# Relational graph convolution, then a normalized top-two mixture-of-experts feed-forward layer

A Trainium2 kernel in raw Bass, and a series of changes to it. Each change is traced through the code, then its result is given.

The kernel first packs the edges, normalizes `x` and, inside `nc.Fori(0, rounds)`, builds adjacency windows and adds relation messages into `p_agg` and from there into `agg_sb`. It then routes each token to two of 16 experts and runs `n` tiles of 128 tokens, where `n` is `NX` plus the number of overflow tiles, through gate, up and down products. Each fp32 operand of these products is split by the scalar engine into a high part and by the vector engine into a low part, and the tensor engine adds three products in PSUM. The sync engine reloads the weight stages, gpsimd gathers tokens, and results go through `y_sb` to `y_dram` before a final weighted sum. Each engine runs its own program, and counting semaphores such as `done`, `split_lo`, `silu_ready` and `hid_ready` order them, with thresholds that grow with the tile index `e`.

## The inputs

The reference program's inputs, by name, type and shape:

~~~text
x: float32 [625, 512]
src: int32 [10625]
dst: int32 [10625]
edge_type_8: int32 [10625]
L0_gnn_W_self: float32 [512, 512]
L0_gnn_b_self: float32 [512]
L0_gnn_W_rel: float32 [16, 512, 512]
L0_gnn_b_rel: float32 [16, 512]
L0_ffn_router_w: float32 [16, 512]
L0_ffn_gate_w: float32 [16, 512, 1024]
L0_ffn_up_w: float32 [16, 512, 1024]
L0_ffn_down_w: float32 [16, 1024, 512]
~~~

## The kernel

This version passes the check below. Parts that the changes do not touch are left out, as marked.

~~~python
from contextlib import ExitStack
import concourse.bass as bass
from concourse import mybir
F32 = mybir.dt.float32
F32R = mybir.dt.float32r
F16 = mybir.dt.float16
I32 = mybir.dt.int32
U32 = mybir.dt.uint32
ALU = mybir.AluOpType
ACT = mybir.ActivationFunctionType
AX = mybir.AxisListType
P = 128
N, D = 625, 512
TP, T = 125, 5
KC = D // P
R = 8
E = 10625
EP, EC = 125, 85
WIN = 16
NW = 40
NPAD = NW * WIN
CH = 3
CAP = CH * P
ROUNDS = -(-E // CAP)
EDGES = 87 * P
KEY = 1024
NX, F = 16, 1024
SLOTS = T * P
FC = F // P
MAXOV = (2 * N - NX) // P
TILES = NX + MAXOV
B_SELF = 32
LN_EPS = 1e-5
def build(nc, x, src, dst, edge_type, w_self, b_self, w_rel, b_rel, router_w, gate_w, up_w, down_w, out):
    ctx = ExitStack()
    with ctx:
        def sb(name, shape, dt, c=ctx):
            return c.enter_context(nc.sbuf_tensor(name, shape, dt))
        def ps(name, shape, dt, c):
            return c.enter_context(nc.psum_tensor(name, shape, dt))
        def sem(name):
            return ctx.enter_context(nc.semaphore(name))
        edges_dram = nc.dram_tensor("edges_dram", [EDGES, 2], F32).ap()
        ln2_dram = nc.dram_tensor("ln2_dram", [N, D], F32).ap()
        y_dram = nc.dram_tensor("y_dram", [TILES * P, D], F32).ap()
# ... lines 46 to 103 left out
        def link(name, engine, instruction):
            steps_done[name] += 1
            instruction.then_inc(chain[name], 1)
            engine.wait_ge(chain[name], steps_done[name])
        def normalize(dve, xs, xn, nth):
            v = nc.vector
            for t in range(T):
# ... lines 111 to 114 left out
            link("dve", dve, i)
            v.tensor_scalar(rstd[:], meanvar[:, :, 1], LN_EPS, None, ALU.add).then_inc(var_ready, 1)
            dve.wait_ge(root_ready, nth + 1)
            link("dve", dve, v.reciprocal(rstd[:], rstd[:]))
            for t in range(T):
                v.tensor_scalar(xn[:, t], xs[:, t], meanvar[:, t, 0:1], rstd[:, t:t + 1],
                                ALU.subtract, ALU.mult).then_inc(ln_ready, 1)
        def roots(act, nth):
            act.wait_ge(var_ready, nth + 1)
            nc.scalar.activation(rstd[:], rstd[:], ACT.Sqrt).then_inc(root_ready, 1)
        with ExitStack() as g:
# ... lines 126 to 136 left out
            def load_first(sp, slot, signal):
                sp.dma_start(w_nat[:, slot], (w_self if slot else w_rel[R]).rearrange("(c p) d -> p c d", p=P)).then_inc(signal, 16)
            with ExitStack() as f:
# ... lines 140 to 161 left out
                def token_columns(a, t):
                    return a[:, :, t * TP:(t + 1) * TP]
                def turned(t):
                    return p_t[:, t, 0:KC * TP].rearrange("p (c n) -> p c n", c=KC)
                block = f.enter_context(nc.Block())
                @block.sync
                def _(sp):
                    sp.dma_start(e_src[:], src.rearrange("(p c) -> p c", p=EP)).then_inc(edge_loaded, 16)
                    sp.dma_start(e_type[:], edge_type.rearrange("(p c) -> p c", p=EP)).then_inc(edge_loaded, 16)
                    sp.wait_ge(consts_ready, 1)
                    sp.dma_start(e_dst[0:EP - 1, :], bass.AP(dst.tensor, 0, [[EC, EP - 1], [1, EC + 1]])).then_inc(edge_loaded, 16)
                    sp.dma_start(e_dst[EP - 1:EP, 0:EC], dst[(EP - 1) * EC:E].rearrange("(a b) -> a b", a=1)).then_inc(edge_loaded, 16)
                    sp.dma_start(x_sb[:], x.rearrange("(t p) d -> p t d", p=TP)).then_inc(x_loaded, 16)
                    sp.dma_start(router_sb[:], router_w).then_inc(small_loaded, 16)
                    sp.dma_start(bias[0:2 * R], b_rel).then_inc(small_loaded, 16)
                    sp.dma_start(bias[B_SELF:B_SELF + 1], b_self.rearrange("(a d) -> a d", a=1)).then_inc(small_loaded, 16)
                    load_first(sp, 1, first_w_loaded)
                    load_first(sp, 0, first_w_loaded)
                    sp.wait_ge(edges_packed, 1)
                    sp.wait_ge(consts_ready, 5)
                    sp.dma_start(edges_dram[0:E, :].rearrange("(p c) k -> p (c k)", p=EP),
                                 e_pack[:].rearrange("p c k -> p (c k)")).then_inc(edges_stored, 16)
                    sp.dma_start(edges_dram[E:EDGES, :].rearrange("(p c) k -> p (c k)", p=7),
                                 e_pad[:].rearrange("p c k -> p (c k)")).then_inc(edges_stored, 16)
                    sp.wait_ge(route_consts, 1)
                    sp.dma_start(y_dram[NX * P:TILES * P, :].rearrange("(c p) d -> p c d", p=P),
                                 zero_rows[:].unsqueeze(1).to_broadcast([P, MAXOV, D])).then_inc(later_cleared, 16)
                    for i in range(2):
                        sp.dma_start(stage_gate[:, 2 * i:2 * i + 2], gate_w[0].rearrange("(c p) f -> p c f", p=P)[:, 2 * i:2 * i + 2]
                                     ).then_inc(loaded["g"][i], 16)
                    sp.wait_ge(edges_stored, 32)
                    sp.wait_ge(later_cleared, 16)
                    sp.wait_ge(small_loaded, 48)
                    sp.wait_ge(first_w_loaded, 32)
                @block.gpsimd
                def _(pool):
                    nc.gpsimd.memset(e_dst[:], 1 << 20).then_inc(consts_ready, 1)
                    nc.gpsimd.iota(iota_i[:], [[1, NPAD]], base=0, channel_multiplier=0).then_inc(consts_ready, 1)
                    nc.gpsimd.memset(ones[:], 1.0).then_inc(consts_ready, 1)
                    pool.wait_ge(consts_ready, 3)
                    nc.gpsimd.affine_select(out=ident[:], in_=ones[:], compare_op=ALU.is_equal, fill=0.0, base=0,
                                            pattern=[[-1, P]], channel_multiplier=1).then_inc(consts_ready, 1)
                    nc.gpsimd.memset(e_pad[:], -1.0).then_inc(consts_ready, 1)
                    nc.gpsimd.memset(zero_rows[:], 0.0).then_inc(route_consts, 1)
                    nc.gpsimd.memset(agg_sb[:], 0.0)
                    nc.gpsimd.memset(first[:], 1.0)
                    nc.gpsimd.affine_select(out=before[:], in_=ones[0:TP, 0:TP], compare_op=ALU.is_gt, fill=0.0, base=0,
                                            pattern=[[1, TP]], channel_multiplier=-1)
                    nc.gpsimd.tensor_copy(ones16[:], ones[0:TP, 0:TP])
                    nc.gpsimd.iota(token_id_i[:], [[TP, T]], base=0, channel_multiplier=1)
                    link("pool", pool, nc.gpsimd.iota(expert_iota_i[:], [[1, NX]], base=0, channel_multiplier=0))
                    nc.gpsimd.tensor_copy(token_id[:], token_id_i[:])
                    nc.gpsimd.tensor_copy(expert_iota[:], expert_iota_i[:])
                    pool.wait_ge(consts_ready, 5)
                    nc.gpsimd.tensor_copy(slot_iota[:], iota_i[0:TP, 0:P])
                @block.vector
                def _(dve):
                    v = nc.vector
                    dve.wait_ge(edge_loaded, 64)
                    dve.wait_ge(consts_ready, 2)
                    v.tensor_scalar(e_win[:], e_dst[:, 0:EC], 4, None, ALU.arith_shift_right)
                    v.tensor_scalar(e_in[:], e_dst[:, 0:EC], WIN - 1, None, ALU.bitwise_and)
                    v.tensor_copy(iota_row[:], iota_i[:])
                    v.tensor_scalar(win_key[:], iota_i[:, 0:NW], float(KEY), None, ALU.mult)
                    v.tensor_copy(e_pack[:, :, 1], e_src[:])
                    v.tensor_tensor(below[:, 0, :], e_dst[:, 0:EC], e_dst[:, 1:EC + 1], ALU.is_gt)
                    link("dve", dve, v.tensor_copy(win_f[:], iota_i[0:EP, 0:NW + 1]))
                    v.tensor_copy(e_winf[:], e_win[:])
                    v.tensor_reduce(counts[:, NW + 1:NW + 2], below[:, 0, :], AX.X, ALU.add)
                    link("dve", dve, v.scalar_tensor_tensor(e_key[:], e_type[:], float(WIN), e_in[:], ALU.mult, ALU.add))
                    v.scalar_tensor_tensor(e_pack[:, :, 0], e_winf[:], float(KEY), e_key[:], ALU.mult, ALU.add).then_inc(edges_packed, 1)
                    link("dve", dve, v.tensor_tensor(below[:], e_winf[:].unsqueeze(1).to_broadcast([EP, NW + 1, EC]),
                                                    win_f[:].unsqueeze(2).to_broadcast([EP, NW + 1, EC]), ALU.is_lt))
                    v.tensor_reduce(counts[:, 0:NW + 1], below[:], AX.X, ALU.add).then_inc(count_ready, 1)
                    dve.wait_ge(x_loaded, 16)
                    normalize(dve, x_sb, xn, 0)
                    dve.wait_ge(count_full, 1)
                    link("dve", dve, v.tensor_copy(crow[:], p_count[0:1, 0:NW + 2]))
                    link("dve", dve, v.tensor_tensor(cdiff[:], crow[:, 1:NW + 1], crow[:, 0:NW], ALU.subtract))
                    link("dve", dve, v.tensor_reduce(flags[:, 0:1], cdiff[:], AX.X, ALU.max))
                    link("dve", dve, v.tensor_scalar(flags[:, 1:2], flags[:, 0:1], float(CAP), None, ALU.is_gt))
                    link("dve", dve, v.tensor_tensor(flags[:, 2:3], flags[:, 1:2], crow[:, NW + 1:NW + 2], ALU.add))
                    link("dve", dve, v.tensor_scalar(flags[:, 3:4], flags[:, 2:3], 0.0, None, ALU.is_equal))
                    v.tensor_scalar(offs[:, 0:NW], crow[:, 0:NW], flags[:, 3:4], None, ALU.mult)
                    v.tensor_scalar(offs[:, NW:NW + 1], flags[:, 3:4], float(1 - ROUNDS), float(ROUNDS), ALU.mult, ALU.add)
                    for t in range(T):
                        dve.wait_ge(tr_hi, t + 1)
                        v.tensor_tensor(token_columns(xt_lo, t), turned(t), token_columns(xt_hi, t).bitcast(F32),
                                        ALU.subtract)
                @block.scalar
                def _(act):
                    s = nc.scalar
                    roots(act, 0)
                    act.wait_ge(consts_ready, 4)
                    s.copy(ident16[:], ident[:])
                    for t in range(T):
                        act.wait_ge(tr_full, t + 1)
                        s.copy(token_columns(xt_hi, t), turned(t)).then_inc(tr_hi, 1)
                @block.tensor
                def _(pe):
                    m = nc.tensor
                    pe.wait_ge(count_ready, 1)
                    pe.wait_ge(consts_ready, 4)
                    m.matmul(p_count[0:1, 0:NW + 2], ones[0:EP, 0:1], counts[:], start=True, stop=True).then_inc(count_full, 1)
                    for t in range(T):
                        pe.wait_ge(ln_ready, t + 1)
                        for dc in range(KC):
                            i = m.transpose(p_t[:, t, dc * TP:(dc + 1) * TP], xn[:, t, dc * P:(dc + 1) * P], ident[0:TP, 0:TP])
                        i.then_inc(tr_full, 1)
            with ExitStack() as f:
# ... lines 272 to 288 left out
                with nc.Fori(0, rounds):
                    with nc.Block() as block:
                        @block.sync
                        def _(sp):
                            def w_load(slot, m, signal):
                                sp.dma_start(w_nat[:, slot], w_rel[m].rearrange("(c p) d -> p c d", p=P)
                                             if isinstance(m, int) else
                                             w_rel[bass.ds(m, 1)].rearrange("a (c p) d -> p (a c) d", p=P)).then_inc(signal, 16)
                            def window(q, k):
                                at = sp.value_load(offs[0:1, bass.ds(4 * q + k, 1)], min_val=0, max_val=EDGES - CAP)
                                sp.dma_start(win_edges[:, k], edges_dram[bass.ds(at, CAP), :].rearrange("(p c) k -> p c k", c=CH)
                                             ).then_inc(win_loaded[k], 16)
                            for k in range(4):
                                window(0, k)
                            sp.wait_ge(t_full, KC)
                            w_load(1, 0, wb_loaded)
                            with sp.Fori(1, NW // 4) as q:
                                for k in range(4):
                                    sp.wait_ge(onehot_ready, 4 * q + k - 3)
                                    window(q, k)
                            with sp.Fori(0, R - 1) as r:
                                sp.wait_ge(t_full, 13 * r + 8)
                                w_load(0, r + R + 1, wa_loaded)
                                sp.wait_ge(t_full, 13 * r + 15)
                                w_load(1, r + 1, wb_loaded)
                            sp.wait_ge(t_full, 13 * (R - 1) + 8)
                            load_first(sp, 0, next_w_loaded)
                            sp.wait_ge(t_full, 13 * (R - 1) + 15)
                            load_first(sp, 1, next_w_loaded)
                            sp.wait_ge(next_w_loaded, 32)
                        @block.vector
                        def _(dve):
# ... lines 321 to 332 left out
                            def w_low(slot, dc, hi, bank=p_tr[:]):
                                dve.wait_ge(wt_hi, hi)
                                v.tensor_tensor(wt_lo_sb[:, slot, dc], bank, wt_hi_sb[:, slot, dc].bitcast(F32),
                                                ALU.subtract).then_inc(wt_lo, 1)
                            def h_low(n, hi):
                                dve.wait_ge(h_hi, hi)
                                v.tensor_tensor(h_lo_sb[:, n % 2], p_h[0:TP, n % 2], h_hi_sb[:, n % 2].bitcast(F32),
                                                ALU.subtract).then_inc(h_lo, 1)
# ... lines 341 to 356 left out
                            v.tensor_scalar(offs[:, 0:NW], offs[:, 0:NW], float(CAP), None, ALU.add)
                            def steps(r, last):
                                for n in range(2 * T):
                                    if n < 2 * T - 1 or not last:
                                        h_low(n + 1, 10 * r + n + 2)
                                    if n < KC:
                                        w_low(1, n, 8 * r + 8 + n + 1)
                                    if n >= T and n < T + KC and not last:
                                        w_low(0, n - T, 8 * r + 12 + n - T + 1)
                            with dve.Fori(0, R - 1) as r:
                                steps(r, False)
                            steps(R - 1, True)
                            dve.wait_ge(deg_full, 1)
                            v.tensor_copy(degree_t[:, 0:4 * TP], p_tr[0:2 * R, 0:4 * TP])
                            v.tensor_copy(degree_t[:, 4 * TP:N], p_h[0:2 * R, 0, 0:TP]).then_inc(deg_copied, 1)
                            for t in range(T):
                                dve.wait_ge(agg_full, t + 1)
                                v.tensor_tensor(agg_sb[:, t], agg_sb[:, t], p_agg[0:TP, t], ALU.add).then_inc(agg_added, 1)
                            v.memset(first[:], 0.0)
                        @block.scalar
                        def _(act):
                            s = nc.scalar
                            def w_high(slot, dc, full, bank=p_tr[:]):
                                act.wait_ge(t_full, full)
                                s.copy(wt_hi_sb[:, slot, dc], bank).then_inc(wt_hi, 1)
                            def h_high(n, full):
                                act.wait_ge(h_full, full)
                                s.copy(h_hi_sb[:, n % 2], p_h[0:TP, n % 2]).then_inc(h_hi, 1)
                            def a_direct(r, st):
                                s.activation(lhs_a[:, st], a16[:, st, r, 0:N] if isinstance(r, int) else a16[:, st, bass.ds(r, 1), 0:N].rearrange("p a n -> p (a n)"),
                                             ACT.Copy, accum_out=degree[:, st, bass.ds(r, 1)]).then_inc(a_ready, 1)
                            def a_turned(r, dt, full):
                                act.wait_ge(t_full, full)
                                s.activation(lhs_at[:, dt].rearrange("p (t n) -> p t n", t=T), p_tr16[:, :, 0:TP], ACT.Copy,
                                             accum_out=degree[:, dt, bass.ds(r + R, 1)]).then_inc(at_ready, 1)
                            def store_counts(q, k):
                                act.wait_ge(a_full, 4 * q + k + 1)
# ... lines 394 to 411 left out
                            for st in range(T):
                                a_direct(0, st)
                            def steps(r, last):
                                base = 13 * r + 8
                                g = 0
# ... lines 417 to 430 left out
                            with act.Fori(0, R - 1) as r:
                                steps(r, False)
                            steps(R - 1, True)
                        @block.tensor
                        def _(pe):
# ... lines 436 to 438 left out
                                    i = m.transpose(bank[:, oc * P:(oc + 1) * P], w_nat[:, slot, oc, dc * P:(dc + 1) * P], ident[:])
                                i.then_inc(t_full, 1)
                            def a_turn(r, dt):
                                for st in range(T):
                                    i = m.transpose(p_tr16[:, st, 0:TP],
                                                    a16[:, st, bass.ds(r, 1), dt * TP:(dt + 1) * TP].rearrange("p a n -> p (a n)"),
                                                    ident16[0:TP, 0:TP])
                                i.then_inc(t_full, 1)
                            def split_product(o, slot, t, dc, start, stop):
                                at = slice(t * TP, (t + 1) * TP)
                                m.matmul(o, xt_hi[:, dc, at], wt_hi_sb[:, slot, dc], start=start, stop=False)
                                m.matmul(o, xt_hi[:, dc, at], wt_lo_sb[:, slot, dc], start=False, stop=False)
                                return m.matmul(o, xt_lo[:, dc, at], wt_hi_sb[:, slot, dc], start=False, stop=stop)
                            def h_product(n):
                                for dc in range(KC):
                                    i = split_product(p_h[0:TP, n % 2], (n // T) % 2, n % T, dc, start=(dc == 0), stop=(dc == KC - 1))
                                i.then_inc(h_full, 1)
                            def add_messages(n):
                                lhs = lhs_a if n < T else lhs_at
                                for t in range(T):
                                    w = lhs[:, n % T, t * TP:(t + 1) * TP]
                                    m.matmul(p_agg[0:TP, t], w, h_hi_sb[:, n % 2], start=False, stop=False)
                                    i = m.matmul(p_agg[0:TP, t], w, h_lo_sb[:, n % 2], start=False, stop=False)
                            def window(q, k):
                                pe.wait_ge(onehot_ready, 4 * q + k + 1)
                                if not (isinstance(q, int) and q == 0 and k < 2):
                                    pe.wait_ge(a_stored, 4 * q + k - 1)
                                for st in range(T):
# ... lines 467 to 498 left out
                            for t in range(T):
                                m.matmul(p_agg[0:TP, t], zero_row[:, 0:TP], zero_row[:], start=True, stop=False)
                            def steps(r, last):
                                for n in range(2 * T):
                                    if n < 2 * T - 1 or not last:
# ... lines 504 to 544 left out
                            for t in range(T):
                                m.matmul(p_agg[0:TP, t], degree_t[:, t * TP:(t + 1) * TP], bias[0:2 * R],
                                         start=False, stop=True).then_inc(agg_full, 1)
                    nc.all_engine_barrier(sems_to_clear=round_sems)
        w_dram = {"g": gate_w, "u": up_w, "d": down_w}
        with ExitStack() as g:
# ... lines 551 to 601 left out
            with ExitStack() as f:
# ... lines 603 to 614 left out
                def _(sp):
                    def load(k, e, i):
                        sp.dma_start(half(stage[k], k, i), w_piece(k, e, i)).then_inc(loaded[k][i], 16)
                    load("u", 0, 0)
                    load("u", 0, 1)
                    sp.wait_ge(ln_ready, 2 * T)
                    sp.dma_start(ln2_dram.rearrange("(t p) d -> p t d", p=TP), xn2[:]).then_inc(ln2_stored, 16)
                    load("d", 0, 0)
                    load("d", 0, 1)
                    def reload(k, e, expert):
                        for i in range(2):
                            sp.wait_ge(split_lo[k], 2 * e - 1 + i)
                            load(k, expert, i)
                    def listed(e):
                        return sp.value_load(tile_expert[0:1, bass.ds(e, 1)], min_val=0, max_val=NX - 1)
                    reload("g", 1, 1)
                    reload("u", 1, 1)
                    reload("g", 2, 2)
                    reload("u", 2, 2)
                    sp.wait_ge(list_ready, 1)
                    n = sp.value_load(later_tiles[:], min_val=0, max_val=MAXOV) + NX
                    with sp.Fori(1, n - 2) as e:
                        reload("d", e, listed(e))
                        reload("g", e + 2, listed(e + 2))
                        reload("u", e + 2, listed(e + 2))
                    reload("d", n - 2, listed(n - 2))
                    reload("d", n - 1, listed(n - 1))
                @block.gpsimd
                def _(pool):
                    q = nc.gpsimd
                    def gather(e, at):
                        q.tensor_copy(column[:], slot_token[:, bass.ds(at, 1)]).then_inc(column_copied, 1)
                        pool.wait_ge(column_copied, e + 1)
                        pool.sem_inc(column_waited, 1)
                        q.indirect_dma_start(tokens[:], None, ln2_dram, bass.IndirectOffsetOnAxis(ap=column[:].bitcast(U32), axis=0)
                                             ).then_inc(tokens_loaded, 16)
                    pool.wait_ge(ln2_stored, 16)
                    pool.wait_ge(slots_ready, 1)
                    gather(0, 0)
                    pool.wait_ge(xt_full, 1)
                    gather(1, 1)
                    pool.wait_ge(list_ready, 1)
                    n = pool.value_load(later_tiles[:], min_val=0, max_val=MAXOV) + NX
                    with pool.Fori(2, n) as e:
                        pool.wait_ge(xt_full, e)
                        gather(e, pool.value_load(tile_column[0:1, bass.ds(e, 1)], min_val=0, max_val=T * NX - 1))
                @block.vector
                def _(dve):
# ... lines 663 to 666 left out
                    normalize(dve, x_sb, xn2, 1)
                    def low(k, e, i):
                        dve.wait_ge(split_hi[k], 2 * e + i + 1)
                        v.tensor_tensor(half(w_lo[k][:], k, i), half(stage[k], k, i), half(w_hi[k][:], k, i).bitcast(F32),
                                        ALU.subtract).then_inc(split_lo[k], 1)
                    def x_low(e):
                        dve.wait_ge(xt_hi_ready, e + 1)
                        v.tensor_tensor(xs_lo[:].rearrange("p c n -> p (c n)"), p_x[:], xs_hi[:].rearrange("p c n -> p (c n)").bitcast(F32),
                                        ALU.subtract).then_inc(xt_lo_ready, 1)
                    def hidden(e):
                        dve.wait_ge(done["u"], e + 1)
                        for i in range(2):
                            dve.wait_ge(silu_ready, 2 * e + i + 1)
                            v.tensor_tensor(hid[:, i * 512:(i + 1) * 512], silu[:, i * 512:(i + 1) * 512], p_up[:, i * 512:(i + 1) * 512],
                                            ALU.mult).then_inc(hid_ready, 1)
                    def h_low(e):
                        for i in range(2):
                            dve.wait_ge(ht_hi_ready, 2 * e + i + 1)
                            v.tensor_tensor(hs_lo[:, 4 * i:4 * i + 4].rearrange("p c n -> p (c n)"), p_ht[:, i * 512:(i + 1) * 512],
                                            hs_hi[:, 4 * i:4 * i + 4].rearrange("p c n -> p (c n)").bitcast(F32),
                                            ALU.subtract).then_inc(ht_lo_ready, 1)
# ... lines 688 to 694 left out
                    def wide(a):
                        return a.unsqueeze(2).to_broadcast([TP, T, NX])
# ... lines 697 to 740 left out
                    ends = cum[0:1, 0].unsqueeze(1).to_broadcast([1, MAXOV, NX])
                    nth = expert_iota[0:1, 0:MAXOV].unsqueeze(2).to_broadcast([1, MAXOV, NX])
                    link("dve", dve, v.tensor_tensor(le[:, 0], ends, nth, ALU.is_le))
                    link("dve", dve, v.tensor_tensor(le[:, 1], le[:, 0], ends, ALU.mult))
                    v.tensor_reduce(over_f[:, 0], le[:, 0], AX.X, ALU.add)
                    link("dve", dve, v.tensor_reduce(over_f[:, 1], le[:, 1], AX.X, ALU.max))
                    v.tensor_scalar(over_f[:, 0], over_f[:, 0], float(NX - 1), None, ALU.min)
                    link("dve", dve, v.tensor_tensor(over_f[:, 2], expert_iota[0:1, 0:MAXOV], over_f[:, 1], ALU.subtract))
                    link("dve", dve, v.tensor_scalar(over_f[:, 2], over_f[:, 2], 1.0, float(T - 1), ALU.add, ALU.min))
                    v.tensor_copy(tile_expert[:, 0:NX], expert_iota[0:1])
                    v.tensor_copy(tile_column[:, 0:NX], expert_iota[0:1])
                    v.tensor_copy(tile_expert[:, NX:TILES], over_f[:, 0])
                    v.scalar_tensor_tensor(tile_column[:, NX:TILES], over_f[:, 2], float(NX), over_f[:, 0], ALU.mult, ALU.add)
                    v.tensor_copy(later_tiles[:], cum[0:1, 0, NX - 1:NX]).then_inc(list_ready, 1)
                    dve.wait_ge(list_ready, 1)
                    dve.wait_ge(exp_ready, 1)
                    link("dve", dve, v.tensor_scalar(best[:, 0], gap[:], 1.0, None, ALU.add))
                    link("dve", dve, v.reciprocal(weight[:, 0], best[:, 0]))
                    v.tensor_tensor(weight[:, 1], weight[:, 0], gap[:], ALU.mult)
                    link("dve", dve, v.tensor_tensor(n_extra, cum[:, 0], n_extra, ALU.subtract))
                    for c in range(2):
                        i = v.tensor_tensor(picked[:, c], hot[:, c], n_extra.unsqueeze(1).to_broadcast([TP, T, NX]), ALU.mult)
                    link("dve", dve, i)
                    link("dve", dve, v.tensor_reduce(later[:], picked[:], AX.X, ALU.add))
                    link("dve", dve, v.tensor_tensor(later[:], later[:], nth_tile[:], ALU.add))
                    link("dve", dve, v.scalar_tensor_tensor(later[:], later[:], float(NX - 1), choice[:], ALU.add, ALU.subtract))
                    link("dve", dve, v.scalar_tensor_tensor(later[:], nth_tile[:], 0.0, later[:], ALU.is_gt, ALU.mult))
                    link("dve", dve, v.tensor_tensor(later[:], later[:], choice[:], ALU.add))
                    v.scalar_tensor_tensor(y_at[:].rearrange("p (c t) -> p c t", c=2), later[:], float(P), step[:], ALU.mult, ALU.add)
                    def next_inputs(e):
                        low("g", e, 0)
                        low("g", e, 1)
                        x_low(e)
                    def down_inputs(e):
                        h_low(e)
                        low("d", e, 0)
                        low("d", e, 1)
                    def body(e):
                        down_inputs(e - 1)
                        next_inputs(e + 1)
                        hidden(e)
                        low("u", e + 1, 0)
                        low("u", e + 1, 1)
                    n = dve.value_load(later_tiles[:], min_val=0, max_val=MAXOV) + NX
                    next_inputs(1)
                    hidden(0)
                    low("u", 1, 0)
                    low("u", 1, 1)
                    with dve.Fori(1, n - 1) as e:
                        body(e)
                    down_inputs(n - 2)
                    hidden(n - 1)
                    down_inputs(n - 1)
                @block.scalar
                def _(act):
                    s = nc.scalar
                    def high(k, e, i):
                        act.wait_ge(loaded[k][i], 16 * e + 16)
                        s.copy(half(w_hi[k][:], k, i), half(stage[k], k, i)).then_inc(split_hi[k], 1)
                    def x_high(e):
                        act.wait_ge(xt_full, e + 1)
                        s.copy(xs_hi[:].rearrange("p c n -> p (c n)"), p_x[:]).then_inc(xt_hi_ready, 1)
                    def silus(e):
                        act.wait_ge(done["g"], e + 1)
                        if not (isinstance(e, int) and e == 0):
                            act.wait_ge(hid_ready, 2 * e)
                        for i in range(2):
                            s.activation(silu[:, i * 512:(i + 1) * 512], p_gate[:, i * 512:(i + 1) * 512], ACT.Silu).then_inc(silu_ready, 1)
                    def h_high(e):
                        for i in range(2):
                            act.wait_ge(ht_full, 2 * e + i + 1)
                            s.copy(hs_hi[:, 4 * i:4 * i + 4].rearrange("p c n -> p (c n)"), p_ht[:, i * 512:(i + 1) * 512]).then_inc(ht_hi_ready, 1)
                    def y_copy(e, first):
                        act.wait_ge(done["d"], e + 1)
                        if not first:
                            act.wait_ge(y_stored, 16 * e)
                        s.copy(y_sb[:], p_y[:]).then_inc(y_copied, 1)
                        act.wait_ge(y_copied, e + 1)
                        act.dma_start(y_dram[bass.ds(e * P, P), :], y_sb[:]).then_inc(y_stored, 16)
                    high("g", 0, 0)
                    high("g", 0, 1)
                    roots(act, 1)
                    for t in range(T):
                        act.wait_ge(x2_full, t + 1)
                        s.copy(xt2[:, t % 2].rearrange("p c n -> p (c n)"), p_t[t % 2]).then_inc(x2_copied, 1)
                    high("u", 0, 0)
                    high("u", 0, 1)
                    act.wait_ge(slots_full, 1)
                    s.copy(slot_token[:], p_slots).then_inc(slots_ready, 1)
                    act.wait_ge(gap_ready, 1)
                    s.activation(gap[:], gap[:], ACT.Exp).then_inc(exp_ready, 1)
                    x_high(0)
                    def next_inputs(e):
                        act.wait_ge(done["g"], e)
                        high("g", e, 0)
                        high("g", e, 1)
                        silus(e - 1)
                        x_high(e)
                        act.wait_ge(done["u"], e)
                        high("u", e, 0)
                        high("u", e, 1)
                    def body(e, nth):
                        h_high(e - 1)
                        if nth != 1:
                            y_copy(e - 2, nth == 2)
                        high("d", e - 1, 0)
                        high("d", e - 1, 1)
                        next_inputs(e + 1)
                    next_inputs(1)
                    act.wait_ge(list_ready, 1)
                    n = act.value_load(later_tiles[:], min_val=0, max_val=MAXOV) + NX
                    body(1, 1)
                    body(2, 2)
                    with act.Fori(3, n - 1) as e:
                        body(e, None)
                    h_high(n - 2)
                    y_copy(n - 3, False)
                    high("d", n - 2, 0)
                    high("d", n - 2, 1)
                    silus(n - 1)
                    h_high(n - 1)
                    y_copy(n - 2, False)
                    high("d", n - 1, 0)
                    high("d", n - 1, 1)
                    y_copy(n - 1, False)
                    act.wait_ge(y_stored, 16 * n)
                    act.sem_inc(all_stored, 1)
                @block.tensor
                def _(pe):
                    m = nc.tensor
                    for dc in range(KC):
# ... lines 872 to 895 left out
                    i.then_inc(slots_full, 1)
                    def wide_product(k, e, into):
                        for c in range(KC):
                            if c % 2 == 0:
                                pe.wait_ge(split_lo[k], 2 * e + c // 2 + 1)
                            for x_part, w_part in ((xs_hi, w_hi), (xs_hi, w_lo), (xs_lo, w_hi)):
                                for h in range(2):
                                    i = m.matmul(into[:, h * 512:(h + 1) * 512], x_part[:, c], w_part[k][:, c, h * 512:(h + 1) * 512],
                                                 start=(c == 0 and x_part is xs_hi and w_part is w_hi),
                                                 stop=(c == KC - 1 and x_part is xs_lo))
                        i.then_inc(done[k], 1)
                    def turn_tokens(e):
                        pe.wait_ge(tokens_loaded, 16 * e + 16)
                        for c in range(KC):
                            i = m.transpose(p_x[:, c * P:(c + 1) * P], tokens[:, c * P:(c + 1) * P], ident[:])
                        i.then_inc(xt_full, 1)
                    def turn_hidden(e):
                        for h in range(2):
                            pe.wait_ge(hid_ready, 2 * e + h + 1)
                            for c in range(4 * h, 4 * h + 4):
                                i = m.transpose(p_ht[:, c * P:(c + 1) * P], hid[:, c * P:(c + 1) * P], ident[:])
                            i.then_inc(ht_full, 1)
                    def down(e, first):
                        if not first:
                            pe.wait_ge(y_copied, e)
                        for c in range(FC):
                            if c % 4 == 0:
                                pe.wait_ge(ht_lo_ready, 2 * e + c // 4 + 1)
                                pe.wait_ge(split_lo["d"], 2 * e + c // 4 + 1)
                            m.matmul(p_y[:], hs_hi[:, c], w_hi["d"][:, c], start=(c == 0), stop=False)
                            m.matmul(p_y[:], hs_hi[:, c], w_lo["d"][:, c], start=False, stop=False)
                            i = m.matmul(p_y[:], hs_lo[:, c], w_hi["d"][:, c], start=False, stop=(c == FC - 1))
                        i.then_inc(done["d"], 1)
                    def body(e, nth, last):
                        if nth != 0:
                            turn_hidden(e - 1)
                            pe.wait_ge(silu_ready, 2 * e)
                        pe.wait_ge(xt_lo_ready, e + 1)
                        wide_product("g", e, p_gate)
                        wide_product("u", e, p_up)
                        if not last:
                            turn_tokens(e + 1)
                        if nth != 0:
                            down(e - 1, nth == 1)
                    turn_tokens(0)
                    body(0, 0, False)
                    body(1, 1, False)
                    pe.wait_ge(list_ready, 1)
                    n = pe.value_load(later_tiles[:], min_val=0, max_val=MAXOV) + NX
                    with pe.Fori(2, n - 1) as e:
                        body(e, None, False)
                    body(n - 1, None, True)
                    turn_hidden(n - 1)
                    down(n - 1, False)
            with ExitStack() as f:
                rows = [stage["g"].rearrange("p c f -> p (c f)")[0:TP, 0:T * D].rearrange("p (t d) -> p t d", t=T),
                        stage["u"].rearrange("p c f -> p (c f)")[0:TP, 0:T * D].rearrange("p (t d) -> p t d", t=T)]
                block = f.enter_context(nc.Block())
                @block.gpsimd
                def _(pool):
                    for t in range(T):
                        for c, signal in enumerate((first_loaded, second_loaded)):
                            nc.gpsimd.indirect_dma_start(rows[c][:, t], None, y_dram,
                                                         bass.IndirectOffsetOnAxis(ap=y_at[:, c * T + t:c * T + t + 1].bitcast(U32), axis=0)
                                                         ).then_inc(signal[t], 16)
                @block.vector
                def _(dve):
                    v = nc.vector
                    for t in range(T):
                        dve.wait_ge(first_loaded[t], 16)
                        link("dve", dve, v.scalar_tensor_tensor(x_sb[:, t], rows[0][:, t], weight[:, 0, t:t + 1], x_sb[:, t], ALU.mult, ALU.add))
                        dve.wait_ge(second_loaded[t], 16)
                        v.scalar_tensor_tensor(x_sb[:, t], rows[1][:, t], weight[:, 1, t:t + 1], x_sb[:, t], ALU.mult, ALU.add).then_inc(combined, 1)
                @block.sync
                def _(sp):
                    for t in range(T):
                        sp.wait_ge(combined, t + 1)
                        sp.dma_start(out[t * TP:(t + 1) * TP, :], x_sb[:, t]).then_inc(out_stored, 16)
                    sp.wait_ge(out_stored, 16 * T)
NAMES = ["x", "src", "dst", "edge_type_8", "L0_gnn_W_self", "L0_gnn_b_self", "L0_gnn_W_rel", "L0_gnn_b_rel",
         "L0_ffn_router_w", "L0_ffn_gate_w", "L0_ffn_up_w", "L0_ffn_down_w"]
def kernel(**inputs):
# ... lines 978 to 982 left out
    args = [nc.dram_tensor(n, a.shape, mybir.dt.from_np(a.dtype), kind="ExternalInput").ap() for n, a in arrays.items()]
    out = nc.dram_tensor("out", (N, D), F32, kind="ExternalOutput").ap()
# ... lines 985 to 988 left out
~~~

## The check

Each version is built for the chip and then run in the instruction-level simulator with its race detector on. The run must end, and the outputs must be finite and agree with the reference within bounds. A version can fail by a data race (a PSUM bank conflict among them), a semaphore race, a deadlock, NaN or inf, wrong values, a read of memory that it has not written, or a refusal by the build. The simulator fills memory that was never written with NaN and refuses most reads of bytes that still belong to an earlier tile.

## Change 1, to the kernel above

~~~diff
--- before.py
+++ after.py
@@ -802,8 +802,6 @@
                         s.copy(xs_hi[:].rearrange("p c n -> p (c n)"), p_x[:]).then_inc(xt_hi_ready, 1)
                     def silus(e):
                         act.wait_ge(done["g"], e + 1)
-                        if not (isinstance(e, int) and e == 0):
-                            act.wait_ge(hid_ready, 2 * e)
                         for i in range(2):
                             s.activation(silu[:, i * 512:(i + 1) * 512], p_gate[:, i * 512:(i + 1) * 512], ACT.Silu).then_inc(silu_ready, 1)
                     def h_high(e):
~~~

The change removes from `silus` the wait on `hid_ready` at `2 * e`, so that only `done["g"]` at `e + 1` stands before the two Silu activations. Two things are to be checked: whether `done["g"]` at `e + 1` implies that `hidden(e - 1)` has finished reading `silu`, and whether `p_gate` keeps its product until both activations of `silus(e)` have read it.

`silu` is written by the two activations of `silus(e)` and read by the two `tensor_tensor` instructions of `hidden(e - 1)`. Each of those adds 1 to `hid_ready`, so the count is 2e once both reads are over. On the tensor engine every `body` with `nth != 0` begins with `turn_hidden(e - 1)`, whose waits `2 * e + h + 1` come to 2e - 1 and 2e. Only then does it issue `wide_product("g", e, p_gate)`, whose last matmul raises `done["g"]` to e + 1. `nth` is 0 for tile 0 alone, and the removed test skipped that tile too. So `done["g"]` at `e + 1` already implies `hid_ready` at 2e.

`p_gate` is written next by the gate product of tile e + 1. That `body` first waits `pe.wait_ge(silu_ready, 2 * e)` with its own index, which is 2e + 2. Each `silus` call adds 2, so the count needs both activations of `silus(e)`; for tile 0 the threshold is 2. The product stays in place until both have read it.

Verdict: it passes the check.

Result: the version passed the check.

## Change 2, to the kernel above

~~~diff
--- before.py
+++ after.py
@@ -926,25 +926,26 @@
                             m.matmul(p_y[:], hs_hi[:, c], w_lo["d"][:, c], start=False, stop=False)
                             i = m.matmul(p_y[:], hs_lo[:, c], w_hi["d"][:, c], start=False, stop=(c == FC - 1))
                         i.then_inc(done["d"], 1)
-                    def body(e, nth, last):
-                        if nth != 0:
-                            turn_hidden(e - 1)
-                            pe.wait_ge(silu_ready, 2 * e)
+                    turn_tokens(0)
+                    pe.wait_ge(xt_lo_ready, 1)
+                    wide_product("g", 0, p_gate)
+                    wide_product("u", 0, p_up)
+                    turn_tokens(1)
+                    def body(e, first, last):
                         pe.wait_ge(xt_lo_ready, e + 1)
+                        pe.wait_ge(silu_ready, 2 * e)
                         wide_product("g", e, p_gate)
+                        turn_hidden(e - 1)
                         wide_product("u", e, p_up)
                         if not last:
                             turn_tokens(e + 1)
-                        if nth != 0:
-                            down(e - 1, nth == 1)
-                    turn_tokens(0)
-                    body(0, 0, False)
-                    body(1, 1, False)
+                        down(e - 1, first)
                     pe.wait_ge(list_ready, 1)
                     n = pe.value_load(later_tiles[:], min_val=0, max_val=MAXOV) + NX
+                    body(1, True, False)
                     with pe.Fori(2, n - 1) as e:
-                        body(e, None, False)
-                    body(n - 1, None, True)
+                        body(e, False, False)
+                    body(n - 1, False, True)
                     turn_hidden(n - 1)
                     down(n - 1, False)
             with ExitStack() as f:
~~~

The change moves `turn_hidden(e - 1)` between the gate and up products in the tensor engine's loop, peels off expert 0, and reads `n` before `body(1, True, False)`. Two things are to be checked: whether the new order leaves no cycle of waits with the scalar and vector engines, and whether `p_up` and `p_ht` are overwritten only after their last readers have finished.

The old `body(1, 1, False)` began with `turn_hidden(0)`, which needs `hidden(0)`, and the new one begins by waiting for `x_low(1)`; the vector engine raises `list_ready` before both. Reading `n` first therefore holds back nothing. In `body(e, first, last)` the gate product, `turn_hidden(e - 1)` and the up product need `silus(e - 1)`, `x_low(e)`, `hidden(e - 1)` and the split halves of e. The scalar engine issues its share in `next_inputs(e)`, ahead of `h_high(e - 1)`; the vector engine issues its share ahead of `h_low(e - 1)`. These steps wait for `done["g"]` and `done["u"]` at e and `xt_full` at e + 1, all from the preceding tensor body or the peeled expert 0. `down(e - 1, first)` then needs `h_low(e - 1)`, the `d` halves and `y_copy(e - 2)`, all served by steps already issued.

`p_up` is read by `hidden(e - 1)`, which brings `hid_ready` to 2e. `turn_hidden(e - 1)` waits for 2e and stands before `wide_product("u", e, p_up)`.

`p_ht` is read by `h_high(e - 2)` and then `h_low(e - 2)`, which brings `ht_lo_ready` to 2e - 2. `down(e - 2, ...)` waits for that count before `turn_hidden(e - 1)` is issued.

Verdict: it passes the check.

Result: the version passed the check.

## Change 3, on top of change 2

~~~diff
--- before.py
+++ after.py
@@ -630,13 +630,13 @@
                     reload("g", 1, 1)
                     reload("u", 1, 1)
                     reload("g", 2, 2)
-                    reload("u", 2, 2)
                     sp.wait_ge(list_ready, 1)
                     n = sp.value_load(later_tiles[:], min_val=0, max_val=MAXOV) + NX
                     with sp.Fori(1, n - 2) as e:
+                        reload("u", e + 1, listed(e + 1))
                         reload("d", e, listed(e))
                         reload("g", e + 2, listed(e + 2))
-                        reload("u", e + 2, listed(e + 2))
+                    reload("u", n - 1, listed(n - 1))
                     reload("d", n - 2, listed(n - 2))
                     reload("d", n - 1, listed(n - 1))
                 @block.gpsimd
@@ -753,6 +753,9 @@
                     v.scalar_tensor_tensor(tile_column[:, NX:TILES], over_f[:, 2], float(NX), over_f[:, 0], ALU.mult, ALU.add)
                     v.tensor_copy(later_tiles[:], cum[0:1, 0, NX - 1:NX]).then_inc(list_ready, 1)
                     dve.wait_ge(list_ready, 1)
+                    low("g", 1, 0)
+                    low("g", 1, 1)
+                    x_low(1)
                     dve.wait_ge(exp_ready, 1)
                     link("dve", dve, v.tensor_scalar(best[:, 0], gap[:], 1.0, None, ALU.add))
                     link("dve", dve, v.reciprocal(weight[:, 0], best[:, 0]))
@@ -767,30 +770,26 @@
                     link("dve", dve, v.scalar_tensor_tensor(later[:], nth_tile[:], 0.0, later[:], ALU.is_gt, ALU.mult))
                     link("dve", dve, v.tensor_tensor(later[:], later[:], choice[:], ALU.add))
                     v.scalar_tensor_tensor(y_at[:].rearrange("p (c t) -> p c t", c=2), later[:], float(P), step[:], ALU.mult, ALU.add)
-                    def next_inputs(e):
-                        low("g", e, 0)
-                        low("g", e, 1)
-                        x_low(e)
-                    def down_inputs(e):
-                        h_low(e)
-                        low("d", e, 0)
-                        low("d", e, 1)
-                    def body(e):
-                        down_inputs(e - 1)
-                        next_inputs(e + 1)
-                        hidden(e)
-                        low("u", e + 1, 0)
-                        low("u", e + 1, 1)
+                    def body(e, last):
+                        hidden(e - 1)
+                        low("u", e, 0)
+                        low("u", e, 1)
+                        h_low(e - 1)
+                        low("d", e - 1, 0)
+                        low("d", e - 1, 1)
+                        if not last:
+                            low("g", e + 1, 0)
+                            low("g", e + 1, 1)
+                            x_low(e + 1)
                     n = dve.value_load(later_tiles[:], min_val=0, max_val=MAXOV) + NX
-                    next_inputs(1)
-                    hidden(0)
-                    low("u", 1, 0)
-                    low("u", 1, 1)
-                    with dve.Fori(1, n - 1) as e:
-                        body(e)
-                    down_inputs(n - 2)
+                    body(1, False)
+                    with dve.Fori(2, n - 1) as e:
+                        body(e, False)
+                    body(n - 1, True)
                     hidden(n - 1)
-                    down_inputs(n - 1)
+                    h_low(n - 1)
+                    low("d", n - 1, 0)
+                    low("d", n - 1, 1)
                 @block.scalar
                 def _(act):
                     s = nc.scalar
@@ -802,8 +801,6 @@
                         s.copy(xs_hi[:].rearrange("p c n -> p (c n)"), p_x[:]).then_inc(xt_hi_ready, 1)
                     def silus(e):
                         act.wait_ge(done["g"], e + 1)
-                        if not (isinstance(e, int) and e == 0):
-                            act.wait_ge(hid_ready, 2 * e)
                         for i in range(2):
                             s.activation(silu[:, i * 512:(i + 1) * 512], p_gate[:, i * 512:(i + 1) * 512], ACT.Silu).then_inc(silu_ready, 1)
                     def h_high(e):
@@ -830,36 +827,37 @@
                     act.wait_ge(gap_ready, 1)
                     s.activation(gap[:], gap[:], ACT.Exp).then_inc(exp_ready, 1)
                     x_high(0)
-                    def next_inputs(e):
-                        act.wait_ge(done["g"], e)
-                        high("g", e, 0)
-                        high("g", e, 1)
-                        silus(e - 1)
-                        x_high(e)
+                    silus(0)
+                    high("g", 1, 0)
+                    high("g", 1, 1)
+                    x_high(1)
+                    def body(e, nth, last):
+                        if nth != 1:
+                            y_copy(e - 2, nth == 2)
                         act.wait_ge(done["u"], e)
                         high("u", e, 0)
                         high("u", e, 1)
-                    def body(e, nth):
+                        act.wait_ge(hid_ready, 2 * e)
+                        silus(e)
                         h_high(e - 1)
                         if nth != 1:
-                            y_copy(e - 2, nth == 2)
+                            act.wait_ge(done["d"], e - 1)
                         high("d", e - 1, 0)
                         high("d", e - 1, 1)
-                        next_inputs(e + 1)
-                    next_inputs(1)
+                        if not last:
+                            act.wait_ge(done["g"], e + 1)
+                            high("g", e + 1, 0)
+                            high("g", e + 1, 1)
+                            x_high(e + 1)
                     act.wait_ge(list_ready, 1)
                     n = act.value_load(later_tiles[:], min_val=0, max_val=MAXOV) + NX
-                    body(1, 1)
-                    body(2, 2)
+                    body(1, 1, False)
+                    body(2, 2, False)
                     with act.Fori(3, n - 1) as e:
-                        body(e, None)
-                    h_high(n - 2)
-                    y_copy(n - 3, False)
-                    high("d", n - 2, 0)
-                    high("d", n - 2, 1)
-                    silus(n - 1)
+                        body(e, None, False)
+                    body(n - 1, None, True)
+                    y_copy(n - 2, False)
                     h_high(n - 1)
-                    y_copy(n - 2, False)
                     high("d", n - 1, 0)
                     high("d", n - 1, 1)
                     y_copy(n - 1, False)
~~~

The change reorders the weight reloads, the vector engine's loop and the scalar engine's loop, and moves the `hid_ready` wait from `silus` into `body`. Two things are to be checked: whether each engine's new order lets every wait be met by work that the others reach first, and whether `w_hi["d"]`, `hid` and `silu` are rewritten only after their last readers have finished.

For e of 2 or more the scalar `body(e, ...)` opens on `done["d"]` at e - 1 and `done["u"]` at e, both from the tensor `body(e - 1)`; `body(1, 1, False)` opens on `done["u"]` at 1, from the peeled expert 0. `hid_ready` at 2e comes from `hidden(e - 1)`, first in the vector `body(e)`, which needs `silus(e - 1)`. `silus(e)` needs the gate product of e, whose `high("g", e, ...)` and `x_high(e)` closed the scalar round before or, for e of 1, stand before `body(1, 1, False)`. `low("u", e, ...)` follows `high("u", e, ...)`, so the up product and `turn_tokens(e + 1)` bring `xt_full` to e + 2 for `x_high(e + 1)`. The reloads of `u` e, `d` e - 1 and `g` e + 1 wait for low parts of the vector `body(e - 1)`. The moved `x_low(1)` precedes the wait on `exp_ready`, which the scalar engine raises before `x_high(0)`.

`w_hi["d"]` is last read by `down(e - 2)`, and `act.wait_ge(done["d"], e - 1)` precedes `high("d", e - 1, 0)`; before the last write `y_copy(n - 2, False)` waits for n - 1. `hid` is read by `turn_hidden(e - 1)`, issued before the up product of e, and `hidden(e)` waits for `done["u"]` at e + 1. The Trainium skill's page "TensorE: Matmul & The Clock Gate" states that matmuls complete in program order. `silu` is guarded by `hid_ready` at 2e.

Verdict: it passes the check.

Result: the version passed the check.

## Change 4, on top of change 3

~~~diff
--- before.py
+++ after.py
@@ -183,12 +183,12 @@
                                  e_pack[:].rearrange("p c k -> p (c k)")).then_inc(edges_stored, 16)
                     sp.dma_start(edges_dram[E:EDGES, :].rearrange("(p c) k -> p (c k)", p=7),
                                  e_pad[:].rearrange("p c k -> p (c k)")).then_inc(edges_stored, 16)
+                    for i in range(2):
+                        sp.dma_start(stage_gate[:, 2 * i:2 * i + 2], gate_w[0].rearrange("(c p) f -> p c f", p=P)[:, 2 * i:2 * i + 2]
+                                     ).then_inc(loaded["g"][i], 16)
                     sp.wait_ge(route_consts, 1)
                     sp.dma_start(y_dram[NX * P:TILES * P, :].rearrange("(c p) d -> p c d", p=P),
                                  zero_rows[:].unsqueeze(1).to_broadcast([P, MAXOV, D])).then_inc(later_cleared, 16)
-                    for i in range(2):
-                        sp.dma_start(stage_gate[:, 2 * i:2 * i + 2], gate_w[0].rearrange("(c p) f -> p c f", p=P)[:, 2 * i:2 * i + 2]
-                                     ).then_inc(loaded["g"][i], 16)
                     sp.wait_ge(edges_stored, 32)
                     sp.wait_ge(later_cleared, 16)
                     sp.wait_ge(small_loaded, 48)
@@ -445,7 +445,7 @@
                                                     ident16[0:TP, 0:TP])
                                 i.then_inc(t_full, 1)
                             def split_product(o, slot, t, dc, start, stop):
-                                at = slice(t * TP, (t + 1) * TP)
+                                at = bass.ds(t * TP, TP)
                                 m.matmul(o, xt_hi[:, dc, at], wt_hi_sb[:, slot, dc], start=start, stop=False)
                                 m.matmul(o, xt_hi[:, dc, at], wt_lo_sb[:, slot, dc], start=False, stop=False)
                                 return m.matmul(o, xt_lo[:, dc, at], wt_hi_sb[:, slot, dc], start=False, stop=stop)
~~~

The change issues the first gate weight loads before the wait on `route_consts`, and writes the token slice in `split_product` with `bass.ds`. Two things are to be checked: whether `stage_gate` holds nothing still in use when its loads are issued earlier, and whether `bass.ds(t * TP, TP)` selects the same columns of `xt_hi` and `xt_lo` for every `t`.

The two loads move ahead of `sp.wait_ge(route_consts, 1)` and of the store that reads `zero_rows`. `route_consts` is raised by `nc.gpsimd.memset(zero_rows[:], 0.0)`. The gpsimd work before that memset writes `e_dst`, `iota_i`, `ones`, `ident` and `e_pad`, and each adds 1 to `consts_ready`. `sp.wait_ge(consts_ready, 5)` still stands before the loads, so the only order given up is against `zero_rows`. In the version it starts from, the `y_dram` store reads `zero_rows` while the loads write `stage_gate`, with no wait between them: two live tensors with separate bytes. Each `loaded["g"][i]` still receives 16, the threshold of `high("g", 0, i)`.

`bass.ds` takes a start and a size: `edges_dram[bass.ds(at, CAP), :]` is 384 rows, split with `c=CH` into 128 by 3. `bass.ds(t * TP, TP)` is 125 columns from 0, 125, 250, 375 or 500, and the last ends at 625, which is `N`. The old slice ran from 125t to 125(t + 1), the same columns. Integer starts are already in use, as in `gather(0, 0)`. All three matmuls take the one `at`, so `xt_hi` and `xt_lo` stay aligned.

Verdict: it passes the check.

Result: the version passed the check.
